# A change to a kernel

A Trainium2 kernel in raw Bass. Each change is traced through the code before it is run; then its result is given, and at the end why.

## The inputs

From the reference program:

~~~python
kernel_name = 'mk_conv_attn_hybrid_d2_conv_nchw128_a54a5c'
~~~

The reference program's inputs, by name, type and shape:

~~~text
x: float32 [8, 128, 64, 64]
L0_conv_pos_proj_w: float32 [128, 128]
L0_conv_local_w: float32 [128, 1, 3, 3]
L0_conv_W_in: float32 [4, 128, 648]
L0_conv_conv_w: float32 [4, 4, 384]
L0_conv_A_log: float32 [4, 8]
L0_conv_dt_bias: float32 [4, 8]
L0_conv_Dp: float32 [4, 8]
L0_conv_norm_w: float32 [4, 256]
L0_conv_W_out: float32 [4, 256, 128]
L0_conv_se_w1: float32 [5, 2]
L0_conv_se_b1: float32 [2]
L0_conv_se_w2: float32 [2, 5]
L0_conv_se_b2: float32 [5]
L0_conv_proj_w: float32 [128, 640]
L0_conv_gn_gamma: float32 [128]
L0_conv_gn_beta: float32 [128]
L1_attn_Wq: float32 [128, 128]
L1_attn_bq: float32 [128]
L1_attn_Wk: float32 [128, 128]
L1_attn_bk: float32 [128]
L1_attn_Wv: float32 [128, 128]
L1_attn_bv: float32 [128]
L1_ffn_router_w: float32 [128, 8]
L1_ffn_router_b: float32 [8]
L1_ffn_expert_w: float32 [8, 128, 128]
L1_ffn_expert_b: float32 [8, 128]
~~~

## The kernel

This version passes the check below. Parts that the changes do not touch are left out, as marked.

~~~python
from contextlib import ExitStack
import numpy as np
import concourse.bass as bass
from concourse import mybir
F32 = mybir.dt.float32
BF16 = mybir.dt.bfloat16
ALU = mybir.AluOpType
ACT = mybir.ActivationFunctionType
AX = mybir.AxisListType
P = 128
NB = 8
HW = 64
L = HW * HW
NBR = 4
DIN, DS, NH, HD = 256, 64, 8, 32
TAPS = 4
XT = 3
Q = 128
UT = 2 * Q
ROWS = UT // HW
NG = L // UT
BG = 2
BU = BG * NBR
ROWF = HW + 6
SLABS = HW // ROWS
HEAD = 4
# ... lines 27 to 31 left out
CONVS = NG * NBR + 2
SILUS = NG * NBR + 1
AHEAD = 2 * NG * NBR + 1
# ... lines 35 to 42 left out
def hybrid_kernel(nc, a):
    with ExitStack() as ctx:
        def sb(name, shape, dt=F32):
            return ctx.enter_context(nc.sbuf_tensor(name, shape, dt))
        def sem(name):
            return ctx.enter_context(nc.semaphore(name))
        ident = sb("ident", [P, P])
        upto = sb("upto", [P, P])
        after = sb("after", [P, P])
# ... lines 52 to 71 left out
        at = {}
# ... lines 73 to 84 left out
        ust = [[sb(f"ust{p}{i}", [P, UT]) for i in range(NBR)] for p in range(2)]
        pre = [sb(f"pre{i}", [P, XT, 3 + UT]) for i in range(2)]
        past = [sb(f"past{i}", [P, XT, 3]) for i in range(NBR)]
        acc = [arena[:, i * XT * UT:(i + 1) * XT * UT].rearrange("c (t n) -> c t n", t=XT) for i in range(2)]
# ... lines 89 to 95 stand in the diff
        xd = [sb(f"xd{i}", [P, 2, DIN]) for i in range(2)]
        state = [sb(f"state{i}", [P, 2, DIN]) for i in range(NBR)]
        hd = [arena[:, 3584 + i * UT:3584 + (i + 1) * UT] for i in range(2)]
# ... lines 99 to 114 left out
        wd = [sb(f"wd{i}", [P, 2 * NBR, 2, NH]) for i in range(2)]
        cum = [sb(f"cum{i}", [P, UT], BF16) for i in range(2)]
        cr = sb("cr", [96, UT])
        sums = sb("sums", [P, 8])
# ... lines 119 to 125 left out
        factor_step = sem("factor_step")
# ... lines 127 to 142 left out
        C = slice(DS, P)
        def bank(name, n=1):
            return ctx.enter_context(nc.psum_tensor(name, [P, 512 * n], F32))
        px = bank("px", 2)
        pz = bank("pz")
        pd = bank("pd", 2)
        py = bank("py")
        pt = bank("pt")
        pyt = bank("pyt")
        XS = XT * UT
        def local_out(q):
            return (px[:, 0:TT], px[:, TT:2 * TT], pd[:, 0:TT])[q]
        x_tile_in = [sem("x_tile_in0"), sem("x_tile_in1")]
        pool_set, image_begun, row_added, local_step, fuse_step, norm_step = (sem(n) for n in
            ("pool_set", "image_begun", "row_added", "local_step", "fuse_step", "norm_step"))
        weights_in, pos_mm, params_scaled, selectors_made, a_step, image_in = (sem(n) for n in
            ("weights_in", "pos_mm", "params_scaled", "selectors_made", "a_step", "image_in"))
        xp_ready, local_ready, out_stored, abs_ready, log_step = (sem(n) for n in
            ("xp_ready", "local_ready", "out_stored", "abs_ready", "log_step"))
        poly_step, part_step, past_kept, tap_step, y3_ready, decay_rows_mm = (sem(n) for n in
            ("poly_step", "part_step", "past_kept", "tap_step", "y3_ready", "decay_rows_mm"))
        decay_ready, sums_act, desc_mm, se_step, se_nonlin = (sem(n) for n in
            ("decay_ready", "sums_act", "desc_mm", "se_step", "se_nonlin"))
        se_ready, gn_step, group_mm, group_rsqrt, affine_ready, gelu_ready = (sem(n) for n in
            ("se_ready", "gn_step", "group_mm", "group_rsqrt", "affine_ready", "gelu_ready"))
        local_mm, x1_ready, kv_step, logits_mm, logits_step, gate_step, gates_exp = (sem(n) for n in
            ("local_mm", "x1_ready", "kv_step", "logits_mm", "logits_step", "gate_step", "gates_exp"))
        gates_ready, gates_turned, gates_copied = (sem(n) for n in
            ("gates_ready", "gates_turned", "gates_copied"))
        staged, wd_ready, hd_ready, y4_ready = (sem(n) for n in
            ("staged", "wd_ready", "hd_ready", "y4_ready"))
        dt_mm, cum_mm, x_mm, bc_mm, pairs_mm, decay_mm = (sem(n) for n in
            ("dt_mm", "cum_mm", "x_mm", "bc_mm", "pairs_mm", "decay_mm"))
        power_stored = [sem("power_stored0"), sem("power_stored1")]
        power_copied, powers_in, factors_ready, factors_stored, branch_normed = (sem(n) for n in
            ("power_copied", "powers_in", "factors_ready", "factors_stored", "branch_normed"))
        sums_dve, sums_step = sem("sums_dve"), sem("sums_step")
        factor_in = [sem("factor_in0"), sem("factor_in1")]
        y_mm, state_mm, z_mm, out_mm, proj_mm = (sem(n) for n in
# ... lines 182 to 189 stand in the diff
            ("proj_copied", "squares_ready", "rstd_ready", "k_ready", "q_ready", "xst_ready"))
        ln_ready, half_ready, quarter_ready, x_copied, x_tap0, bc_tap0 = (sem(n) for n in
            ("ln_ready", "half_ready", "quarter_ready", "x_copied", "x_tap0", "bc_tap0"))
        dtx_ready, lna_ready, cum_ready, acc_ready, xbc_ready, mix_ready = (sem(n) for n in
            ("dtx_ready", "lna_ready", "cum_ready", "acc_ready", "xbc_ready", "mix_ready"))
        xd0_ready, xd1_ready, state_ready, y_taken, zg_ready, fused_ready = (sem(n) for n in
            ("xd0_ready", "xd1_ready", "state_ready", "y_taken", "zg_ready", "fused_ready"))
        centered, normed, kv_summed, x2_ready, weighed, out_ready = (sem(n) for n in
            ("centered", "normed", "kv_summed", "x2_ready", "weighed", "out_ready"))
        def head_start(eng, guards):
            for guard in guards:
                eng.sem_inc(guard, HEAD)
# ... lines 202 to 226 left out
        def _(sp):
# ... lines 228 to 231 left out
            def image(b, following):
# ... lines 233 to 244 left out
                for r in range(4 * NBR):
# ... lines 246 to 248 left out
                    sp.dma_start(factor_rows[r % 2], factor_dram[i:i + 1, q * L // 4:(q + 1) * L // 4]
                                 .broadcast_to([P, L // 4])).then_inc(factor_in[r % 2], 16)
# ... lines 251 to 265 left out
            with sp.Fori(0, NB - 1) as b:
                image(b, a["x"][bass.ds(b + 1, 1)].rearrange("o c n -> (o c) n"))
            image(NB - 1, a["x"][0])
# ... lines 269 to 275 stand in the diff
            pool.memset(mhalf[:], -0.5).then_inc(pool_set, 1)
            pool.wait_ge(weights_in, 16 * len(loads))
            pool.wait_ge(pool_set, 1)
            def stage(b, g, i, p):
# ... lines 280 to 282 left out
                ins.then_inc(staged, 1)
            def add_rows(rows):
                n = HW if rows == slice(0, HW) else ROWS
                pool.tensor_tensor(interior[:, rows, 0:HW], br[4][:, rows, :],
                                   pos[:, 0, rows].unsqueeze(2).broadcast_to([P, n, HW]), ALU.add).then_inc(row_added, 1)
# ... lines 288 to 296 left out
            with pool.Fori(0, NB) as b:
                pool.wait_ge(xp_ready, (b + 1) * SLABS)
                pool.tensor_tensor(sv[:], epsy[:], epsy[:], ALU.mult).then_inc(image_begun, 1)
                for i in range(NBR):
# ... lines 301 to 305 left out
                    ins.then_inc(staged, 1)
                pool.wait_ge(cum_exp, HEAD + b * (NG + 1) + 1)
                pool.tensor_tensor(wd[0][:, :, 1, :], ec[0][:, 0, :].rearrange("c (u h) -> c u h", h=NH),
                                       wd[0][:, :, 0, :], ALU.mult).then_inc(wd_ready, 1)
                def gate_outputs(n, k):
                    pool.wait_ge(y_taken, HEAD + n + 1)
# ... lines 312 to 314 left out
                    pool.wait_ge(out_mm, HEAD + n - 1)
                    pool.tensor_tensor(y4[k % 2][:], carried[:], zg[k % 2][:], ALU.mult).then_inc(y4_ready, 1)
                def body(gg, head):
# ... lines 318 to 333 stand in the diff
                        dec = ec[p][:, 1, (j * NBR + i) * NH:(j * NBR + i + 1) * NH]
                        pool.tensor_tensor(
                            hd[j].rearrange("c (h d) -> c h d", h=NH),
                            state[i][:, j, :].rearrange("c (h d) -> c h d", h=NH),
                            dec.unsqueeze(2).broadcast_to([P, NH, HD]), ALU.mult).then_inc(hd_ready, 1)
                    for k in range(BU):
                        i, p = k % NBR, k // NBR
                        n, m = u + k, c + 2 * k
                        decay_state(0, m)
                        if k > 0 or not head:
# ... lines 344 to 350 stand in the diff
                                stage(b, g2 + p + 1, q, 1 - p)
                        if i == 3:
                            pool.wait_ge(cum_exp, HEAD + g17 + p + 2)
                            pool.wait_ge(xd0_ready, HEAD + n - 3)
                            pool.wait_ge(xd1_ready, HEAD + n - 3)
                            w = 1 - p
                            pool.tensor_tensor(
                                wd[w][:, :, 1, :], ec[w][:, 0, :].rearrange("c (u h) -> c u h", h=NH),
                                wd[w][:, :, 0, :], ALU.mult).then_inc(wd_ready, 1)
# ... lines 360 to 366 left out
                with pool.Fori(0, L // (2 * P)) as s2:
                    e = pool.snap(b * (L // P) + s2 * 2)
                    rows = bass.ds(s2 * ROWS, ROWS)
                    for h in range(2):
# ... lines 371 to 377 left out
                        pool.wait_ge(quarter_ready, HEAD + e + h - 1)
                        pool.tensor_tensor(half_sum[h], mix[h][:, 0:4, :], mix[h][:, 4:8, :], ALU.add).then_inc(half_ready, 1)
# ... lines 380 to 384 left out
        def _(pe):
            mm = nc.tensor.matmul
# ... lines 387 to 390 left out
            mm(pyt[:, 0:HW], pos_w[DS:P, :], pos_t[DS:P, :], start=True, stop=True).then_inc(pos_mm, 1)
# ... lines 392 to 414 left out
            with pe.Fori(0, NB) as b:
                pe.wait_ge(xp_ready, (b + 1) * SLABS)
                pe.wait_ge(staged, HEAD + (b * (NG + 1) + 1) * NBR)
                project_steps(0)
                pe.wait_ge(lna_ready, HEAD + b * (NG + 1) + 1)
                sum_decays(0)
                pe.wait_ge(cum_exp, HEAD + b * (NG + 1) + 1)
                pe.wait_ge(cum_ready, HEAD + b * (NG + 1) + 1)
                project_x(0, 0, (0, 1), x_mm)
                project_x(0, 0, (2,), bc_mm)
                def decays(k, j, g, q):
                    p, i = k // NBR % 2, k % NBR
                    pe.wait_ge(cum_ready, HEAD + g + k // NBR + 1)
                    pe.wait_ge(ebuf_ready, HEAD + q)
                    part = cum[p][:, j * Q:(j + 1) * Q]
                    for half in range(2):
                        r = i * NH + half * 4
                        mm(pd[:, half * 512:(half + 1) * 512], part,
                           minus[:, r:r + 4, :].unsqueeze(3).broadcast_to([P, 4, 32, 4]),
                           start=True, stop=False, skip_group_check=True)
                        for h in range(4):
                            ins = mm(pd[:, half * 512 + h * Q:half * 512 + (h + 1) * Q],
# ... lines 437 to 447 stand in the diff
                       skip_group_check=True).then_inc(pairs_mm, 1)
                def spread_decays(k):
                    p, i = k // NBR % 2, k % NBR
                    for half in range(2):
                        r = i * NH + half * 4
                        ins = mm(pz[:, half * UT:(half + 1) * UT],
# ... lines 454 to 456 left out
                decays(0, 0, b * (NG + 1), b * AHEAD)
                spread_decays(0)
                pe.wait_ge(x_copied, HEAD + b * (CONVS + 1) + 1)
# ... lines 460 to 466 stand in the diff
                project_x(2, 0, (2,), bc_mm)
                def project_out(i, n, k):
                    pe.wait_ge(squared, HEAD + n + 1)
                    for t in range(2):
                        for q in range(4):
                            mm(px[q * 32:(q + 1) * 32, 0:HW], ones[:, 0:32], squares[:, t, q * HW:(q + 1) * HW],
                               start=(t == 0), stop=(t == 1), skip_group_check=True)
                    for t in range(2):
                        ins = mm(px[:, UT:2 * UT], w_out[:, i, t, :], y4[k % 2][:, t, :], start=(t == 0), stop=(t == 1),
                                 skip_group_check=True)
                    ins.then_inc(out_mm, 1)
                def body(gg, head):
                    u, c = pe.snap(b * (NG * NBR) + gg * BU), pe.snap(b * (NG * NBR * 2) + gg * 2 * BU)
                    x, g17 = pe.snap(b * CONVS + gg * BU), pe.snap(b * (NG + 1) + gg * BG)
                    us, a_ = pe.snap(b * ((NG + 1) * NBR) + gg * BU), pe.snap(b * AHEAD + gg * 2 * BU)
                    v_, xl = pe.snap(b * SILUS + gg * BU), pe.snap(b * (CONVS + 1) + gg * BU)
                    def project_x_ahead(k):
                        pe.wait_ge(staged, HEAD + us + k + 4)
                        pe.wait_ge(x_copied, HEAD + xl + k + 3)
                        pe.wait_ge(branch_copied, HEAD + u + k - 1)
                        project_x((k + 3) % NBR, ((k + 3) // NBR) % 2, (0, 1), x_mm)
                    def add_state(k, j, m):
                        pe.wait_ge((xd0_ready, xd1_ready)[j], HEAD + u + k + 1)
# ... lines 490 to 496 stand in the diff
                        pe.wait_ge((xd0_ready, xd1_ready)[j], HEAD + u + k + 1)
                        if j == 0:
                            pe.wait_ge(y_taken, HEAD + u + k)
                        pe.wait_ge(state_ready, HEAD + m)
                        for h in range(NH):
                            at = (h // 4) * UT + j * Q
                            mm(py[(h % 4) * HD:(h % 4 + 1) * HD, at:at + Q], xd[j][:, 0, h * HD:(h + 1) * HD],
                               mix[j][:, h, :], start=True, stop=True, skip_group_check=True)
                        for half in range(2):
                            at = half * UT + j * Q
                            ins = mm(pyt[:, at:at + Q], state[k % NBR][C, j, half * P:(half + 1) * P],
                                     xbc[k % 2][C, 2, j * Q:(j + 1) * Q], start=True, stop=True, skip_group_check=True)
                        ins.then_inc(y_mm, 1)
                    def gate(k, n):
                        pe.wait_ge(decay_ready, HEAD + n + 1)
                        p, i = k // NBR, k % NBR
                        for t in range(2):
                            ins = mm(pz[:, t * UT:(t + 1) * UT], w_in[:, i, t * P:(t + 1) * P], ust[p][i][:],
                                     start=True, stop=True, skip_group_check=True)
                        ins.then_inc(z_mm, 1)
                    for k in range(BU):
# ... lines 518 to 524 stand in the diff
                            pe.wait_ge(state_ready, HEAD + m)
                            project_steps(1 - p)
                            project_x_ahead(k)
                        if i == 3:
                            pe.wait_ge(lna_ready, HEAD + g17 + p + 2)
                            pe.wait_ge(bc_copied, HEAD + x + k + 3)
                            pe.wait_ge(state_ready, HEAD + m)
                            sum_decays(1 - p)
                        outputs(k, 0, m)
                        if i == 2:
                            pe.wait_ge(dtx_ready, HEAD + g17 + p + 2)
                        if i == 3:
                            pe.wait_ge(cum_exp, HEAD + g17 + p + 2)
                            pe.wait_ge(part_step, (g17 + p + 1) * 5 + 2)
                        add_state(k, 0, m)
                        gate(k, n)
# ... lines 541 to 547 stand in the diff
                        spread_decays(k + 1)
                        if k > 0 or not head:
                            pe.wait_ge(x_copied, HEAD + xl + k + 4)
                            project_out((k - 1) % NBR, n - 1, k - 1)
                        pe.wait_ge(bc_copied, HEAD + x + k + 3)
                        pe.wait_ge(state_ready, HEAD + m + 2)
# ... lines 554 to 562 left out
                pe.wait_ge(bc_copied, HEAD + (b + 1) * CONVS)
                pe.wait_ge(state_ready, HEAD + (b + 1) * (2 * NG * NBR))
                pe.wait_ge(ebuf_ready, HEAD + (b + 1) * AHEAD)
# ... lines 566 to 588 left out
                mm(pt[:, 8:10], group_avg[:], gst[:, 2:4], start=True, stop=True).then_inc(group_mm, 1)
                def tile(buf, t):
                    return buf[:, bass.ds(t * TT, TT)]
                def norm_tokens(pass_):
                    with pe.Fori(0, NT // 2) as tp:
                        for h in range(2):
# ... lines 595 to 603 left out
                            mm((pz, py)[h][:], mean_w[:], tile(brf[0], t), start=True, stop=True).then_inc(mean_mm, 1)
                    with pe.Fori(0, NT // 2) as tp:
                        for h in range(2):
                            t = tp * 2 + h
                            e = (b * 2 + pass_) * NT + t
                            pe.wait_ge(ln_ready, HEAD + e - 1)
                            pe.wait_ge(squares_ready, HEAD + e + 1)
                            mm((pt, pyt)[h][:], mean_w[:], tile(brf[2], t), start=True, stop=True).then_inc(var_mm, 1)
                norm_tokens(0)
                with pe.Fori(0, NT // 2) as tp:
                    for h in range(2):
# ... lines 615 to 618 left out
                        mm(px[:, h * TT:(h + 1) * TT], wqkv[:, 2, :], tile(brf[1], t), start=True, stop=True).then_inc(kv_mm, 1)
                with pe.Fori(0, NT // 2) as tp:
                    for h in range(2):
                        t = tp * 2 + h
                        pe.wait_ge(q_ready, HEAD + b * NT + t - 1)
                        mm((pz, py)[h][:], wqkv[:, 0, :], tile(brf[1], t), start=True, stop=True).then_inc(q_mm, 1)
# ... lines 625 to 646 left out
                def combine(h, e, s):
                    pe.wait_ge(quarter_ready, HEAD + e + 1)
# ... lines 649 to 663 left out
                        combine(h, e + h - 2, s2 * 2 + h - 2)
                for h in range(2):
                    combine(h, e0 + L // P - 2 + h, L // P - 2 + h)
# ... lines 667 to 673 stand in the diff
            af(sel[:], selbase[:], ACT.Copy)
            af(sel_rows[:], selbase[:].unsqueeze(2).broadcast_to([96, 32, HD]), ACT.Copy)
            for p in range(2):
                for j in range(2):
                    af(cum[p][96:P, j * Q:(j + 1) * Q].rearrange("r (s q) -> r s q", q=4),
                       ident[96:P, 96:P].unsqueeze(2).broadcast_to([32, 32, 4]), ACT.Copy)
            af(minus[0:96, :, :], selbase[:].unsqueeze(2).broadcast_to([96, 32, 32]), ACT.Copy, scale=-1.0)
            af(minus[96:P, :, :], after[96:P, 96:P].unsqueeze(1).broadcast_to([32, 32, 32]), ACT.Copy,
               scale=NEVER).then_inc(selectors_made, 1)
            af(par("A"), par("A"), ACT.Exp).then_inc(a_step, 1)
            def step_sizes(q):
                act.wait_ge(dtx_ready, HEAD + q + 1)
                act.wait_ge(lna_ready, HEAD + q)
# ... lines 687 to 689 left out
                af(dte[:, 2, :], dte[:, 1, :], ACT.Exp, scale=-1.0).then_inc(dt_exp, 1)
            def decay_factors(q, p):
                act.wait_ge(cum_mm, HEAD + q + 1)
                act.wait_ge(part_step, q * 5 + 2)
                af(ec[p][:].rearrange("c a n -> c (a n)"), px[:, XS + GC:XS + 3 * GC], ACT.Exp).then_inc(cum_exp, 1)
            def copy_x(k, i, xl, xn, vn):
                act.wait_ge(x_mm, HEAD + xl + 1)
                act.wait_ge(acc_ready, HEAD + xn - 1)
                o = pre[k % 2]
                af(o[:, 0:2, 0:3], past[i][:, 0:2, :], ACT.Copy)
                af(o[:, 0:2, 3:3 + UT], px[:, 0:2 * UT].rearrange("c (t n) -> c t n", t=2), ACT.Copy).then_inc(x_copied, 1)
                act.wait_ge(xbc_ready, HEAD + vn - 1)
# ... lines 702 to 705 left out
                af(past[i][:, 0:2, :], o[:, 0:2, UT:UT + 3], ACT.Copy).then_inc(past_kept, 1)
            def copy_bc(k, i, b, xn, vn):
                act.wait_ge(bc_mm, HEAD + xn + b + 1)
                act.wait_ge(acc_ready, HEAD + xn - 1)
                o = pre[k % 2]
                af(o[:, 2, 0:3], past[i][:, 2, :], ACT.Copy)
                af(o[:, 2, 3:3 + UT], px[:, 2 * UT:3 * UT], ACT.Copy).then_inc(bc_copied, 1)
                act.wait_ge(xbc_ready, HEAD + vn - 1)
                act.wait_ge(bc_copied, HEAD + xn + 1)
                af(acc[k % 2][:, 2, :], o[:, 2, 0:UT], ACT.Copy, scale=conv_w[:, i, 2, 0:1]).then_inc(bc_tap0, 1)
                af(past[i][:, 2, :], o[:, 2, UT:UT + 3], ACT.Copy).then_inc(past_kept, 1)
            def conv_tanh(k, xn, vn):
                act.wait_ge(acc_ready, HEAD + xn + 1)
                act.wait_ge(xbc_ready, HEAD + vn)
                af(th[:], acc[k % 2], ACT.Tanh).then_inc(conv_tanh_ready, 1)
            def copy_b(k, xn):
                act.wait_ge(xbc_ready, HEAD + xn + 1)
                af(bt[k % 2][C, :], xbc[k % 2][0:DS, 2, :], ACT.Copy).then_inc(bt_ready, 1)
            with act.Fori(0, NB) as b:
                act.wait_ge(out_stored, HEAD + b * 16 * (L // (2 * P)))
                step_sizes(b * (NG + 1))
                act.wait_ge(hd_ready, HEAD + b * (NG * NBR * 2))
                decay_factors(b * (NG + 1), 0)
                xl = act.snap(b * (CONVS + 1))
                copy_x(0, 0, xl, b * CONVS, b * SILUS)
                copy_bc(0, 0, b, b * CONVS, b * SILUS)
                conv_tanh(0, b * CONVS, b * SILUS)
                copy_x(1, 1, xl + 1, b * CONVS + 1, b * SILUS + 1)
                copy_bc(1, 1, b, b * CONVS + 1, b * SILUS + 1)
# ... lines 735 to 744 stand in the diff
                    af(ebuf[:].rearrange("c h t -> c (h t)"), pd[:], ACT.Exp).then_inc(ebuf_ready, 1)
                decay_exp(b * (NG * NBR * 2), b * AHEAD)
                copy_tokens(0, b * (NG * NBR), b * (NG * NBR * 2), b * AHEAD)
                conv_tanh(1, b * CONVS + 1, b * SILUS + 1)
                copy_x(2, 2, xl + 2, b * CONVS + 2, b * SILUS + 2)
                def square(k, n):
                    act.wait_ge(y4_ready, HEAD + n + 1)
                    act.wait_ge(out_mm, HEAD + n)
                    af(squares[:], y4[k % 2][:], ACT.Square, scale=DIN ** -0.5).then_inc(squared, 1)
                def store_branch(i, k, n, g, pairs):
                    act.wait_ge(out_mm, HEAD + n + 1)
                    act.wait_ge(power_stored[k % 2], HEAD + pairs * 16)
                    af(power[k % 2][:], px[:, 0:HW], ACT.Copy).then_inc(power_copied, 1)
# ... lines 758 to 761 left out
                def spread_exp(k, n, v_):
                    act.wait_ge(decay_rows_mm, HEAD + v_ + 1)
                    act.wait_ge(y_taken, HEAD + n - 1)
                    af(decay[k % 2][:].rearrange("c t n -> c (t n)"), pz[:], ACT.Exp).then_inc(decay_ready, 1)
                def body(gg, head):
                    u, c = act.snap(b * (NG * NBR) + gg * BU), act.snap(b * (NG * NBR * 2) + gg * 2 * BU)
                    x, a_ = act.snap(b * CONVS + gg * BU), act.snap(b * AHEAD + gg * 2 * BU)
                    v_, xl_ = act.snap(b * SILUS + gg * BU), act.snap(b * (CONVS + 1) + gg * BU)
                    g17 = act.snap(b * (NG + 1) + gg * BG)
                    g2 = gg * BG if head else act.snap(gg * BG)
                    half_u = act.snap(b * (NG * NBR // 2) + gg * (BU // 2))
                    for k in range(BU):
# ... lines 774 to 780 left out
                        if i == 3:
                            act.wait_ge(hd_ready, HEAD + m - 6)
# ... lines 783 to 788 left out
                        act.wait_ge(y4_ready, HEAD + n - 1)
# ... lines 790 to 821 left out
                with act.Fori(0, NT // 2) as tp:
                    for h in range(2):
# ... lines 824 to 826 left out
                        af(tile(brf[1], t), px[:, h * TT:(h + 1) * TT], ACT.Copy).then_inc(proj_copied, 1)
# ... lines 828 to 831 left out
                def norm_tokens(pass_):
# ... lines 833 to 838 left out
                    with act.Fori(0, NT // 2) as tp:
                        for h in range(2):
# ... lines 841 to 843 left out
                            af(tile(brf[2], t), (pt, pyt)[h][:], ACT.Ln, bias=eps[:, 0:1]).then_inc(ln_ready, 1)
                    with act.Fori(0, NT // 2) as tp:
                        for h in range(2):
                            t = tp * 2 + h
                            e = (b * 2 + pass_) * NT + t
                            act.wait_ge(ln_ready, HEAD + e + 1)
                            af(tile(brf[2], t), tile(brf[2], t), ACT.Exp, scale=-0.5).then_inc(rstd_ready, 1)
# ... lines 851 to 868 left out
                for t in range(NT):
                    act.wait_ge(gates_turned, b * NT + t + 1)
                    af(brf[2][0:NE, t * TT:(t + 1) * TT], (pt, pyt)[t % 2][0:NE, :], ACT.Copy).then_inc(gates_copied, 1)
                with act.Fori(0, L // (2 * P)) as s2:
                    e = act.snap(b * (L // P) + s2 * 2)
                    for h in range(2):
                        act.wait_ge(expert_mm, HEAD + e + h - 1)
                        af(xst[h], brf[1][:, bass.ds(s2 * (2 * P) + h * P, P)], ACT.Copy).then_inc(xst_ready, 1)
# ... lines 877 to 883 stand in the diff
            v.memset(eps[:], LN_EPS)
            v.memset(eps4[:], 4 * GN_EPS)
            v.memset(branch_sums[:], 0.0)
            dve.wait_ge(weights_in, 16 * len(loads))
            dve.wait_ge(pos_mm, 1)
            for r in range(9):
                v.tensor_scalar(local_diag[:, r, :], ident[:], local_w[:, r:r + 1], None, ALU.mult)
# ... lines 891 to 903 left out
            def step_bias(q):
                dve.wait_ge(dt_mm, HEAD + q + 1)
                dve.wait_ge(dt_exp, HEAD + q)
                v.tensor_tensor(dtx[:].rearrange("c (j n) -> c j n", j=2),
                                    px[:, XS:XS + GC].rearrange("c (j n) -> c j n", j=2),
                                    par("dtb").unsqueeze(1).broadcast_to([P, 2, NBR * NH]), ALU.add).then_inc(dtx_ready, 1)
            def softplus(q, p, r):
                steps = len(LOG1P)
                e = dte[:, 2, :]
                if r == 0:
                    dve.wait_ge(dt_exp, HEAD + q + 1)
# ... lines 915 to 919 left out
                elif r == steps:
                    dve.wait_ge(poly_step, (q + 1) * steps)
                    v.tensor_tensor(wd[p][:, :, 0, :], dtp[:].rearrange("c (u h) -> c u h", h=NH),
                                    dte[:, 0, :].rearrange("c (u h) -> c u h", h=NH), ALU.add).then_inc(log_step, 1)
# ... lines 924 to 930 left out
                else:
                    dve.wait_ge(log_step, q * 2 + 2)
                    v.tensor_copy(lna3[:].rearrange("c j (a n) -> c j a n", a=3),
                                  lna[:].rearrange("c (j n) -> c j n", j=2).unsqueeze(2).broadcast_to([P, 2, 3, 32])
                                  ).then_inc(lna_ready, 1)
            SOFTPLUS = len(LOG1P) + 3
            def split_sums(q, p, r):
# ... lines 938 to 951 left out
                else:
                    dve.wait_ge(part_step, q * 5 + 5)
                    v.tensor_copy(cum[p][64:96, :], cr[64:96, :]).then_inc(cum_ready, 1)
            def convolve(k, i, b, xn, r, t):
                if r > 1:
                    dve.wait_ge(tap_step, xn * (XT * (TAPS - 2)) + (r - 2) * XT + t + 1)
                elif t < 2:
                    dve.wait_ge(x_tap0, HEAD + xn + b + 1)
                else:
                    dve.wait_ge(bc_tap0, HEAD + xn + 1)
                o = acc[k % 2][:, t, :]
                ins = v.scalar_tensor_tensor(o, pre[k % 2][:, t, r:r + UT], conv_w[:, i, t, r:r + 1], o, ALU.mult, ALU.add)
                if r < TAPS - 1:
                    ins.then_inc(tap_step, 1)
                elif t == XT - 1:
                    ins.then_inc(acc_ready, 1)
            def silu(k, b, xn, m):
                dve.wait_ge(conv_tanh_ready, HEAD + xn + b + 1)
                dve.wait_ge(y_mm, HEAD + m)
                dve.wait_ge(bt_ready, HEAD + xn - 1)
                v.scalar_tensor_tensor(xbc[k % 2].rearrange("c t n -> c (t n)"),
                                           th[:].rearrange("c t n -> c (t n)"), 1.0,
                                           acc[k % 2].rearrange("c t n -> c (t n)"), ALU.add, ALU.mult).then_inc(xbc_ready, 1)
            with dve.Fori(0, NB) as b:
                for i in range(NBR):
# ... lines 977 to 980 left out
                    softplus(b * (NG + 1), 0, r)
                for r in range(5):
                    split_sums(b * (NG + 1), 0, r)
                for r in range(1, TAPS):
                    for t in range(XT):
                        convolve(0, 0, b, b * CONVS, r, t)
                silu(0, b, b * SILUS, b * (NG * NBR * 2))
                for r in range(1, TAPS):
                    for t in range(XT):
                        convolve(1, 1, b, b * CONVS + 1, r, t)
                def take_outputs(i, k, n):
                    dve.wait_ge(y_mm, HEAD + 2 * n + 2)
                    dve.wait_ge(y3_ready, n)
# ... lines 994 to 996 left out
                    for t in range(2):
                        ins = v.scalar_tensor_tensor(inside[:, t, :], xbc[k % 2][:, t, :], skip[:, i, t:t + 1],
                                                     py[:, t * UT:(t + 1) * UT], ALU.mult, ALU.add)
                    ins.then_inc(y_taken, 1)
                def body(gg, head):
# ... lines 1002 to 1020 stand in the diff
                        v.scalar_tensor_tensor(mix[j][:], ebuf[:], 1.0, gm[j][:].unsqueeze(1).broadcast_to([P, NH, P]),
                                               ALU.min, ALU.mult).then_inc(mix_ready, 1)
                    def update_state(i, j, m):
                        dve.wait_ge(state_mm, HEAD + m + 1)
                        dve.wait_ge(hd_ready, HEAD + m + 1)
                        v.tensor_tensor(state[i][C, 1 - j, :], hd[j][C, :], px[C, XS:XS + DIN], ALU.add).then_inc(state_ready, 1)
# ... lines 1027 to 1036 stand in the diff
                                split_sums(g17 + p + 1, 1 - p, t)
                            convolve(k + 2, (k + 2) % NBR, b, x + k + 2, 1, t)
                        if i == 3:
                            split_sums(g17 + p + 1, 1 - p, 3)
                        if i == 2:
# ... lines 1042 to 1047 stand in the diff
                        update_state(i, 0, m)
                        for t in range(XT):
                            if i == 2:
                                softplus(g17 + p + 1, 1 - p, 1 + t)
                            convolve(k + 2, (k + 2) % NBR, b, x + k + 2, 2, t)
                        if i == 2:
                            softplus(g17 + p + 1, 1 - p, 4)
                        update_state(i, 1, m + 1)
                        for t in range(XT):
# ... lines 1057 to 1076 left out
                dve.wait_ge(bt_ready, HEAD + (b + 1) * SILUS)
                dve.wait_ge(conv_tanh_ready, HEAD + (b + 1) * CONVS)
# ... lines 1079 to 1102 left out
                v.tensor_scalar(se[:, 0:5], pt[:, 0:5], 1.0 / (P * L), None, ALU.mult).then_inc(se_step, 1)
# ... lines 1104 to 1151 left out
                v.tensor_scalar(gst[:, 6:7], pt[:, 9:10], GN_EPS, None, ALU.add).then_inc(norm_step, 1)
# ... lines 1153 to 1167 left out
                def norm_tokens(pass_):
# ... lines 1169 to 1176 left out
                    with dve.Fori(0, NT // 2) as tp:
                        for h in range(2):
                            t = tp * 2 + h
                            e = (b * 2 + pass_) * NT + t
                            dve.wait_ge(rstd_ready, HEAD + e + 1)
# ... lines 1182 to 1204 left out
                v.tensor_tensor(g3[1], pz[:, 0:NS * NE].rearrange("c (s e) -> c s e", e=NE),
                                    par("rb").unsqueeze(1).broadcast_to([P, NS, NE]), ALU.add).then_inc(logits_step, 1)
# ... lines 1207 to 1209 left out
                v.tensor_tensor(g3[2], g3[1], gmx[:, 0, :].unsqueeze(2).broadcast_to([P, NS, NE]), ALU.subtract).then_inc(logits_step, 1)
# ... lines 1211 to 1239 left out
                def weigh(h, e, s):
                    dve.wait_ge(gates_ready, b + 1)
                    dve.wait_ge(expert_mm, HEAD + e + 1)
                    dve.wait_ge(half_ready, HEAD + e - 1)
                    gate = gates[:, 0, s, :] if isinstance(s, int) else gates[:, 0, bass.ds(s, 1), :].rearrange("c o e -> c (o e)")
                    v.tensor_tensor(mix[h][:], (px, pd)[h][:].rearrange("c (e n) -> c e n", e=NE),
                                    gate.unsqueeze(2).broadcast_to([P, NE, P]), ALU.mult).then_inc(weighed, 1)
                def quarter(h, e):
                    dve.wait_ge(half_ready, HEAD + e + 1)
                    dve.wait_ge(comb_mm, HEAD + e - 1)
                    v.tensor_tensor(quarter_sum[h], half_sum[h][:, 0:2, :], half_sum[h][:, 2:4, :],
                                    ALU.add).then_inc(quarter_ready, 1)
# ... lines 1252 to 1318 left out
~~~

## The check

Each version is built for the chip and then run in the instruction-level simulator with its race detector on. The run must end, and the outputs must be finite and agree with the reference within bounds. A version can fail by a data race, a semaphore race, a deadlock, NaN or inf, wrong values, a read of memory that it has not written, or a refusal by the build. The simulator fills memory that was never written with NaN and refuses most reads of bytes that still belong to an earlier tile.

## Change 1, to the kernel above

~~~diff
--- before.py
+++ after.py
@@ -89,7 +89,7 @@
         th = sb("th", [P, XT, UT])
         xbc = [arena[:, i * XT * UT:(i + 1) * XT * UT].rearrange("c (t n) -> c t n", t=XT) for i in range(2, 4)]
         bt = [arena[:, 3072 + i * UT:3072 + (i + 1) * UT] for i in range(2)]
-        xtok = [sb(f"xtok{i}", [P, XT + 1, P]) for i in range(2)]
+        btok = [sb(f"btok{i}", [P, DS]) for i in range(2)]
         ebuf = sb("ebuf", [P, NH, P])
         gm = [sb(f"gm{i}", [P, P]) for i in range(2)]
         mix = [sb(f"mix{i}", [P, NH, P]) for i in range(2)]
@@ -182,8 +182,8 @@
             ("y_mm", "state_mm", "z_mm", "out_mm", "proj_mm"))
         mean_mm, var_mm, kv_mm, q_mm, expert_mm, comb_mm = (sem(n) for n in
             ("mean_mm", "var_mm", "kv_mm", "q_mm", "expert_mm", "comb_mm"))
-        dt_exp, cum_exp, bc_copied, conv_tanh_ready, bt_ready, xtok_ready = (sem(n) for n in
-            ("dt_exp", "cum_exp", "bc_copied", "conv_tanh_ready", "bt_ready", "xtok_ready"))
+        dt_exp, cum_exp, bc_copied, conv_tanh_ready, bt_ready, btok_ready = (sem(n) for n in
+            ("dt_exp", "cum_exp", "bc_copied", "conv_tanh_ready", "bt_ready", "btok_ready"))
         gm_ready, ebuf_ready, squared, tz_ready, branch_copied = (sem(n) for n in
             ("gm_ready", "ebuf_ready", "squared", "tz_ready", "branch_copied"))
         proj_copied, squares_ready, rstd_ready, k_ready, q_ready, xst_ready = (sem(n) for n in
@@ -269,7 +269,7 @@
             sp.wait_ge(out_stored, HEAD + NB * 16 * (L // (2 * P)))
         @block.gpsimd
         def _(pool):
-            head_start(pool, (staged, wd_ready, hd_ready, y4_ready, half_ready, xd1_ready))
+            head_start(pool, (staged, wd_ready, hd_ready, y4_ready, half_ready))
             pool.memset(ones[:], 1.0)
             pool.memset(mean_w[:], 1.0 / P)
             pool.memset(epsy[:], 4e-5)
@@ -318,16 +318,6 @@
                     u, c = pool.snap(b * (NG * NBR) + gg * BU), pool.snap(b * (NG * NBR * 2) + gg * 2 * BU)
                     a_ = pool.snap(b * AHEAD + gg * 2 * BU)
                     g17, g2 = pool.snap(b * (NG + 1) + gg * BG), gg * BG if head else pool.snap(gg * BG)
-                    def scale_tokens(m, t):
-                        pool.wait_ge(xtok_ready, HEAD + t + 1)
-                        pool.wait_ge(wd_ready, HEAD + g17 + p + 1)
-                        pool.wait_ge(y_mm, HEAD + m - 1)
-                        pool.tensor_tensor(
-                            xd[1][:].rearrange("c q (h d) -> c q h d", h=NH),
-                            xtok[1][:, 0:2, :].rearrange("c a (h d) -> c (a h) d", d=HD)
-                            .unsqueeze(1).broadcast_to([P, 2, NH, HD]),
-                            wd[p][:, NBR + i, :, :].unsqueeze(3).broadcast_to([P, 2, NH, HD]),
-                            ALU.mult).then_inc(xd1_ready, 1)
                     def decay_state(j, m):
                         pool.wait_ge(cum_exp, HEAD + g17 + p + 1)
                         pool.wait_ge(state_ready, HEAD + (m - 1 if j == 0 else m))
@@ -344,7 +334,6 @@
                             gate_outputs(n - 1, k - 1)
                         if i == 0:
                             pool.wait_ge(z_mm, HEAD + n)
-                        scale_tokens(m + 1, a_ + 2 * k + 1)
                         decay_state(1, m + 1)
                         if i < 2:
                             for q in (2 * i, 2 * i + 1):
@@ -437,11 +426,13 @@
                                      sel[:, r + h:r + h + 1].broadcast_to([96, P]), part[0:96, :],
                                      start=False, stop=(h == 3), skip_group_check=True)
                     ins.then_inc(decay_mm, 1)
-                def turn_and_pair(k, j, v_, q):
+                def turn_and_pair(k, j, v_, q, n):
                     pe.wait_ge(xbc_ready, HEAD + v_ + k + 1)
-                    pe.wait_ge(xtok_ready, HEAD + q)
-                    for t in range(XT):
+                    pe.wait_ge(btok_ready, HEAD + q)
+                    pe.wait_ge((xd1_ready, xd0_ready)[j], HEAD + n)
+                    for t in range(2):
                         nc.tensor.transpose(pt[:, t * P:(t + 1) * P], xbc[k % 2][:, t, j * Q:(j + 1) * Q], ident[:])
+                    nc.tensor.transpose(pt[:, 2 * P:2 * P + DS], xbc[k % 2][0:DS, 2, j * Q:(j + 1) * Q], ident[0:DS, 0:DS])
                     pe.wait_ge(bt_ready, HEAD + v_ + k + 1)
                     mm(pt[:, XT * P:XT * P + P], bt[k % 2][C, j * Q:(j + 1) * Q],
                        xbc[k % 2][C, 2, j * Q:(j + 1) * Q], start=True, stop=True,
@@ -460,7 +451,7 @@
                 project_x(1, 0, (0, 1), x_mm)
                 pe.wait_ge(bc_copied, HEAD + b * CONVS + 1)
                 project_x(1, 0, (2,), bc_mm)
-                turn_and_pair(0, 0, b * SILUS, b * AHEAD)
+                turn_and_pair(0, 0, b * SILUS, b * AHEAD, b * (NG * NBR))
                 pe.wait_ge(x_copied, HEAD + b * (CONVS + 1) + 2)
                 project_x(2, 0, (0, 1), x_mm)
                 pe.wait_ge(bc_copied, HEAD + b * CONVS + 2)
@@ -490,7 +481,7 @@
                         pe.wait_ge(state_ready, HEAD + m)
                         if j == 0:
                             pe.wait_ge(bc_copied, HEAD + x + k + 3)
-                        mm(px[C, XS:XS + DIN], xtok[j][:, 2, 0:DS], xd[j][:, 1, :], start=True, stop=True,
+                        mm(px[C, XS:XS + DIN], btok[j][:], xd[j][:, 1, :], start=True, stop=True,
                                skip_group_check=True).then_inc(state_mm, 1)
                     def outputs(k, j, m):
                         pe.wait_ge(mix_ready, HEAD + m + 1)
@@ -518,7 +509,7 @@
                         n, m = u + k, c + 2 * k
                         p, i = k // NBR, k % NBR
                         decays(k, 1, g17, a_ + 2 * k + 1)
-                        turn_and_pair(k, 1, v_, a_ + 2 * k + 1)
+                        turn_and_pair(k, 1, v_, a_ + 2 * k + 1, n + 1)
                         if i == 2:
                             pe.wait_ge(staged, HEAD + us + NBR * (p + 2))
                             pe.wait_ge(bc_copied, HEAD + x + k + 3)
@@ -541,7 +532,7 @@
                         if i != 2:
                             project_x_ahead(k)
                         decays(k + 1, 0, g17, a_ + 2 * k + 2)
-                        turn_and_pair(k + 1, 0, v_, a_ + 2 * k + 2)
+                        turn_and_pair(k + 1, 0, v_, a_ + 2 * k + 2, n + 1)
                         add_state(k, 1, m + 1)
                         outputs(k, 1, m + 1)
                         pe.wait_ge(zg_ready, HEAD + n + 1)
@@ -667,7 +658,7 @@
         @block.scalar
         def _(act):
             af = nc.scalar.activation
-            head_start(act, (rstd_ready, ln_ready, dt_exp, cum_exp, bc_copied, conv_tanh_ready, bt_ready, xtok_ready, ebuf_ready,
+            head_start(act, (rstd_ready, ln_ready, dt_exp, cum_exp, bc_copied, conv_tanh_ready, bt_ready, btok_ready, ebuf_ready,
                              squared, tz_ready, decay_ready, branch_copied, power_copied, proj_copied, squares_ready, k_ready,
                              q_ready, xst_ready, x_copied, x_tap0, bc_tap0))
             act.wait_ge(weights_in, 16 * len(loads))
@@ -735,10 +726,8 @@
                 copy_b(0, b * SILUS)
                 def copy_tokens(j, n, m, q):
                     act.wait_ge(pairs_mm, HEAD + q + 1)
-                    act.wait_ge((xd0_ready, xd1_ready)[j], HEAD + n)
-                    act.wait_ge(gm_ready, HEAD + m - 1)
                     act.wait_ge(state_mm, HEAD + m - 1)
-                    af(xtok[j][:].rearrange("c t n -> c (t n)"), pt[:], ACT.Copy).then_inc(xtok_ready, 1)
+                    af(btok[j][:], pt[:, 2 * P:2 * P + DS], ACT.Copy).then_inc(btok_ready, 1)
                 def decay_exp(m, q):
                     act.wait_ge(decay_mm, HEAD + q + 1)
                     act.wait_ge(mix_ready, HEAD + m)
@@ -877,7 +866,7 @@
         @block.vector
         def _(dve):
             v = nc.vector
-            head_start(dve, (quarter_ready, dtx_ready, lna_ready, cum_ready, acc_ready, xbc_ready, mix_ready, xd0_ready, state_ready,
+            head_start(dve, (quarter_ready, dtx_ready, lna_ready, cum_ready, acc_ready, xbc_ready, mix_ready, xd0_ready, xd1_ready, state_ready,
                              gm_ready, y_taken, branch_normed, zg_ready, fused_ready, centered, normed, kv_summed, x2_ready, weighed,
                              out_ready))
             v.memset(xp[:], 0.0)
@@ -1002,19 +991,19 @@
                     u, c = dve.snap(b * (NG * NBR) + gg * BU), dve.snap(b * (NG * NBR * 2) + gg * 2 * BU)
                     x, a_ = dve.snap(b * CONVS + gg * BU), dve.snap(b * AHEAD + gg * 2 * BU)
                     g17, v_ = dve.snap(b * (NG + 1) + gg * BG), dve.snap(b * SILUS + gg * BU)
-                    def scale_tokens(k, m, q):
+                    def scale_tokens(k, j, m, q):
                         p, i = k // NBR, k % NBR
-                        dve.wait_ge(xtok_ready, HEAD + q + 1)
+                        dve.wait_ge(btok_ready, HEAD + q + 1)
+                        v.tensor_tensor(gm[j][:], pt[:, XT * P:(XT + 1) * P], upto[:], ALU.mult).then_inc(gm_ready, 1)
                         dve.wait_ge(wd_ready, HEAD + g17 + p + 1)
                         dve.wait_ge(y_mm, HEAD + m - 1)
                         v.tensor_tensor(
-                            xd[0][:].rearrange("c q (h d) -> c q h d", h=NH),
-                            xtok[0][:, 0:2, :].rearrange("c a (h d) -> c (a h) d", d=HD)
+                            xd[j][:].rearrange("c q (h d) -> c q h d", h=NH),
+                            pt[:, 0:2 * P].rearrange("c (h d) -> c h d", d=HD)
                             .unsqueeze(1).broadcast_to([P, 2, NH, HD]),
-                            wd[p][:, i, :, :].unsqueeze(3).broadcast_to([P, 2, NH, HD]), ALU.mult).then_inc(xd0_ready, 1)
+                            wd[p][:, j * NBR + i, :, :].unsqueeze(3).broadcast_to([P, 2, NH, HD]),
+                            ALU.mult).then_inc((xd0_ready, xd1_ready)[j], 1)
                     def mix_pairs(j, m, q):
-                        dve.wait_ge(xtok_ready, HEAD + q + 1)
-                        v.tensor_tensor(gm[j][:], xtok[j][:, XT, :], upto[:], ALU.mult).then_inc(gm_ready, 1)
                         dve.wait_ge(ebuf_ready, HEAD + q + 1)
                         dve.wait_ge(gm_ready, HEAD + m + 1)
                         dve.wait_ge(y_mm, HEAD + m - 1)
@@ -1027,10 +1016,10 @@
                     for k in range(BU):
                         n, m = u + k, c + 2 * k
                         p, i = k // NBR, k % NBR
+                        scale_tokens(k, 0, m, a_ + 2 * k)
                         if k > 0 or not head:
                             take_outputs((k - 1) % NBR, k - 1, n - 1)
                         mix_pairs(0, m, a_ + 2 * k)
-                        scale_tokens(k, m, a_ + 2 * k)
                         silu(k + 1, b, v_ + k + 1, m)
                         for t in range(XT):
                             if i == 3:
@@ -1042,6 +1031,7 @@
                             step_bias(g17 + p + 1)
                         if i == 3:
                             split_sums(g17 + p + 1, 1 - p, 4)
+                        scale_tokens(k, 1, m + 1, a_ + 2 * k + 1)
                         mix_pairs(1, m + 1, a_ + 2 * k + 1)
                         if i == 2:
                             softplus(g17 + p + 1, 1 - p, 0)
~~~

### Trace

1. The diff, hunk by hunk.
- `xtok` [P,4,P] x2 becomes `btok` [P,64] x2, so SBUF shrinks.
- `xtok_ready` becomes `btok_ready`.
- Pool's head start drops `xd1_ready`. Pool's `scale_tokens` and its call go.
- `turn_and_pair` gains `n`, a wait on `(xd1_ready, xd0_ready)[j]`, and a [64,128] transpose into `pt[:,256:320]`. Three call sites change.
- `add_state` reads `btok[j]`.
- ACT's head start is renamed. `copy_tokens` loses the xd and `gm_ready` waits and copies only 64 columns.
- DVE's head start gains `xd1_ready`. DVE's `scale_tokens` takes `j`, reads `pt`, and writes `gm[j]` and `xd[j]`. `mix_pairs` loses the gm write.
- The j=0 call moves ahead of `take_outputs`. A j=1 call precedes `mix_pairs(1)`.

2. Names and counts. `xd1_ready` was incremented by Pool alone. It is now incremented by DVE alone, with HEAD=4 on DVE. `btok_ready` has ACT as its only incrementer. Each semaphore keeps one ordered source. The left-out lines cannot be searched for an alias of `xtok`.

3. Operands. The DVE gm product takes `pt[:,384:512]` (PSUM) and `upto` (SBUF). The xd product takes `pt[:,0:256]` (PSUM) and `wd` (SBUF). Each has one PSUM tensor input, as the Trainium skill's PSUM page requires. For xd the `pt` operand is [P,8,32] broadcast to [P,2,8,32], and `wd` is broadcast to [P,2,8,32] too. The old view `c a (h d) -> c (a h) d` gave the same head order. `wd[p][:, j*NBR+i]` equals the old `i` for j=0 and the old `NBR+i` for j=1.

4. The narrower transpose. Input rows 0:64 against `ident[0:DS,0:DS]` give [128,64] in columns 256:320. The old `xtok[j][:,2,0:DS]` was exactly that part. Columns 320:384 are no longer written. The readers take 0:256, 256:320 and 384:512, so the hole is never read. The later pair matmul has `start=True` and clears bits but not data, and nothing accumulates there.

5. Can PE overwrite `pt` under a reader? Unit n, j=0 writes it. Then `turn_and_pair(k,1,...,n+1)` waits for `xd0_ready >= HEAD+n+1`, which is the xd0 product of unit n. The gm read sits before it on DVE's FIFO queue. ACT's read is covered by `btok_ready >= HEAD+q`. Next, `turn_and_pair(k+1,0,...,n+1)` waits for `xd1_ready >= HEAD+n+1`, unit n's second half. At the start of image 0 the wait is HEAD+0. For image 1 it is HEAD+64, and 64 units were counted. The extra turn at q=128 has no DVE reader, only ACT's copy, and AHEAD=129 counts it.

6. Do ACT and DVE collide on `pt`? ACT copies after `pairs_mm`, and DVE starts after `btok_ready >= HEAD+q+1`. The next ACT copy needs a new `pairs_mm`, which needs the xd wait of step 5. So the two engines take turns on that bank.

7. Write-after-read on `btok` and `xd`. `btok[j]` is read only by `add_state`, and `copy_tokens` keeps `state_mm >= HEAD+m-1`, i.e. state index m-2, the same j. `xd[j]` is read by both `outputs` and `add_state`. DVE waits `y_mm >= HEAD+m-1` for the first. For the second, `btok_ready` carries the `state_mm` wait. In the printed lines `gm[j]` is read only by `mix_pairs` on DVE. PE's `outputs` for m-2 waited on that mix before issuing the turn that leads to this `btok_ready`.

8. `wd` reuse. Pool rewrites `wd[1-p]` at i=3 after `xd0_ready` and `xd1_ready >= HEAD+n-3`. With n=3 in a later image b this is 64b+3-3=64b, all earlier units. With n=7 it is 4, units 0 to 3. The j=1 reader moved from Pool to DVE, and this wait already names `xd1_ready`. DVE's own `softplus` writes to `wd` follow its reads on the same queue.

9. Waits lost with Pool's block: `btok`/`xtok`, `wd_ready`, `y_mm`. The next Pool work is `decay_state(1)`, whose `hd[1]` reader is DVE's update, covered by `state_ready >= HEAD+m`. Then `stage` rewrites `ust[1-p]`. Its last reader is the gate of unit n-1, and `z_mm >= HEAD+n` at i=0 covers that one. Neither leans on the lost waits.

10. Deadlock, first half. PE's turn(k,1) needs DVE's scale(k,0), which is now first in DVE's iteration k. That needs `btok_ready` for (k,0), whose turn was issued in PE iteration k-1, `y_mm` for (k-1,0), and `wd_ready`. At k=4, `wd_ready` comes from Pool at k=3. Pool there needs `y_taken` of unit 2, taken in DVE iteration 3, and `state_ready` from update(3,0), also iteration 3. At k=0 of an image's first body the prologue supplies `wd`. Moving the scale ahead of `take_outputs(k-1)` makes no cycle.

11. Deadlock, second half. PE's turn(k+1,0) now needs DVE's scale(k,1), which follows silu(k+1) and the r=1 taps of convolve(k+2). Could ACT's copies for k+2 sit behind `copy_tokens` for (k+1,0)? ACT's order is left out, but PE's `add_state(k,0)` waits `bc_copied >= HEAD+x+k+3` and `project_x_ahead(k)` waits `x_copied >= HEAD+xl+k+3`, both ahead of turn(k+1,0). The passing order on ACT must therefore put those copies first. silu(k+1) was already needed by turn(k+1,0). At i=2, `step_bias` needs `project_steps`, issued earlier on PE. At i=3, `split_sums` needs `sum_decays`, also earlier. DVE reaches scale(k,1) before update(k,0), and PE has no earlier wait on that update.

12. `ebuf`. `decay_exp` for (k,1) needs mix(k,0), ahead of scale(k,1). For (k+1,0) it needs mix(k,1), ahead of scale(k+1,0). These chains run forward.

13. Neighbours on PE. The B transpose uses array rows 0:64, and the following pair matmul uses rows 64:128 (`bt[...][C]`). Both write the same bank `pt`, all quadrants, disjoint columns. The Trainium skill's PSUM page says writes from different row tiles into one bank and quadrant can collide, and PE queue order alone does not exclude it. Before, a 128-row transpose stood next to that matmul. The intervening `bt_ready` wait names ACT's copy, not the transpose. On silicon this is a real exposure. No bytes overlap and one engine issues both, so whether the check's detector flags it cannot be settled from the printed lines.

14. After the loop PE reuses `pt`. The only late reader is ACT's copy at q=128, as before. DVE's last read (xd1 of unit 63) precedes the extra turn through its new wait.

15. Weighing. Values, shapes, counts and cross-engine ordering hold. The riskiest new access is DVE reading `pt` directly. It is closed by `pe.wait_ge((xd1_ready, xd0_ready)[j], HEAD + n)` and by `dve.wait_ge(btok_ready, HEAD + q + 1)`. What remains is the row-tile adjacency of step 13, which would show as a bank conflict if modelled, and an unseen `xtok` alias. A pass is expected.

Verdict before the run: it passes the check (chance of passing: 79 in 100).

### Result

The version failed with a data race.

~~~text
PsumBankConflict: PSUM bank conflict (core 0): PE WRITE(pt) and the earlier PE WRITE(pt) both use PSUM bank 6, partitions 0-31, and nothing orders them: the earlier instruction is PE instruction #35 and engine PE is only synchronized with PE instructions through #32. PSUM collision: two Tensor Engine matmuls from different row tiles (stationary operands at SBUF partitions 0 and 64, tiling mode 64x128) write the same PSUM bank quadrant (partitions 0-127 and 0-127) without ordering. The PE array runs different row tiles of one tiling mode concurrently; on trn2 this is NRT error 1004 (PSUM_COLLISION) at 4 or more fp32 columns per matmul and silently wrong sums at 1-2 columns.
Prior Instruction I-1062 :  PE Matmult out=[dt.float32@pt_set+256:[[512, 128], [1, 64]]] in=[dt.float32@ident_set:[[128, 64], [1, 64]], dt.float32@arena_set+2048:[[4096, 64], [1, 128]]] start_tensor_calc=True stop_tensor_calc=True is_transpose=True tile_size=(64, 128) tile_position=(0, 0) 
Current Instruction I-1064 :  PE Matmult wait:S[bt_ready]>=R[PE_tmp_1051] out=[dt.float32@pt_set+384:[[512, 128], [1, 128]]] in=[dt.float32@arena_set+264192:[[4096, 64], [1, 128]], dt.float32@arena_set+265216:[[4096, 64], [1, 128]]] start_tensor_calc=True stop_tensor_calc=True tile_size=(64, 128) tile_position=(64, 0)  update:S[pairs_mm]++1
~~~

## Trying a fix

Step 13 found it: I-1062, the B transpose into `pt` from column 256, runs at tile position (0, 0); I-1064, the pair matmul from column 384, at (64, 0). `bt_ready` orders neither. The repair needs one row tile; a 128-row B transpose restores that at every call.

~~~diff
--- before.py
+++ after.py
@@ -431,7 +431,6 @@
                     pe.wait_ge(btok_ready, HEAD + q)
                     pe.wait_ge((xd1_ready, xd0_ready)[j], HEAD + n)
-                    for t in range(2):
+                    for t in range(XT):
                         nc.tensor.transpose(pt[:, t * P:(t + 1) * P], xbc[k % 2][:, t, j * Q:(j + 1) * Q], ident[:])
-                    nc.tensor.transpose(pt[:, 2 * P:2 * P + DS], xbc[k % 2][0:DS, 2, j * Q:(j + 1) * Q], ident[0:DS, 0:DS])
                     pe.wait_ge(bt_ready, HEAD + v_ + k + 1)
                     mm(pt[:, XT * P:XT * P + P], bt[k % 2][C, j * Q:(j + 1) * Q],
~~~

All three transposes span 128 rows again, the neighbour that the pair matmul had in the passing kernel. Columns 256:320 still hold B for `btok`; 320:384 are written but unread. No count or space changes. The direct DVE reads of `pt` and the moved `xd1_ready` stay, and the early failure may hide a race or deadlock there. The xd and `btok_ready` waits cover those reads as recounted, so a pass is likely. Chance of passing: 84 in 100.

The patched version failed with a data race.

~~~text
RaceCondition: Single-core race (core 0)
WRITE(arena) without proper synchronization with prior op READ(arena) which is DVE instruction #101, but this WRITE is only synchronized with DVE instructions through #98.
Prior Instruction I-6138 : DVE TensorScalarPtr out=[dt.float32@inside_set:[[512, 128], [1, 256]]] in=[dt.float32@arena_set+1536:[[4096, 128], [1, 256]], dt.float32@skip_set:[[8, 128], [1, 1]], dt.float32@py_set:[[512, 128], [1, 256]]] op0=AluOpType.mult reverse0=False op1=AluOpType.add reverse1=False apply_transpose=False is_tensor_scalar_addr=False is_scalar_tensor_tensor=True is_tensor_tensor_scan=False negate_second_output=False 
[cut]
~~~

### A second try, on top of the first

The bank conflict is gone; a second fault that it hid now shows. The cut message does not print the write. DVE instruction #101, I-6138, reads `arena` from 1536, which is `xbc[0]`, in `take_outputs`. In iteration k that call reads `xbc[(k - 1) % 2]`, and `silu(k + 1, ...)` rewrites the same buffer, so it is likely the write. Before change 1, `mix_pairs(0, ...)` issued the `gm` product after `take_outputs` and waited on its `gm_ready`, which covered those reads. The hoisted `scale_tokens(k, 0, ...)` puts that product before them, so the wait covers DVE only through #98, likely that product. A repair must order the reads before `silu`. Unit n-1 brings `y_taken` to HEAD + n; waiting for it there keeps the hoist. The j=1 call crosses no such read.

~~~diff
--- before.py
+++ after.py
@@ -1019,4 +1019,5 @@
                         if k > 0 or not head:
                             take_outputs((k - 1) % NBR, k - 1, n - 1)
+                            dve.wait_ge(y_taken, HEAD + n)
                         mix_pairs(0, m, a_ + 2 * k)
                         silu(k + 1, b, v_ + k + 1, m)
~~~

The increment of `y_taken` rides on the last product of `take_outputs`, so the wait covers both reads of `xbc` before `silu` writes. Its count, HEAD + n, comes from an instruction already issued on DVE, so it can close no cycle. No other count and no space changes. Another ordering that leaned on the old place of the `gm` product, in lines left out, could still show; none is seen in the printed ones. Chance of passing: 80 in 100.

The patched version passed the check.

The runs confirm both orderings: after the first patch the conflict no longer stops the check, and with the `y_taken` wait the version passes; it was not run on a chip. Both faults are cured. The first try's "needs one row tile" is false: a wait on the transpose would also do, and the pair matmul stays a 64-row tile. Naming #98 guesses at left-out lines. The message does not print the write; that it is `silu`'s is read from the printed lines, and the pass with the wait bears it out. The narrowed transpose is given up.

## Why change 1 failed

The Trainium skill's PSUM page and the message decide the first fault: different row tiles of one tiling mode may not write one bank and quadrant unordered, whatever their columns. The 128-row transpose protected these lines before. A chip is exposed too: the page measured error 1004 at 4 or more fp32 columns, and these writes have 64 and 128. This pair on a chip: not run.

The second run shows another rule: a rewrite on the same engine needs a wait that stands for the earlier read's completion, or an explicit drain between them; a wait on a product issued before that read does not serve.

The trace in hindsight. Step 13 found the exact pair, the bank, the row tiles and the reason `bt_ready` does not help, then set it aside: "No bytes overlap and one engine issues both, so whether the check's detector flags it cannot be settled". Both grounds are true but carry no weight: the rule goes by bank and quadrant, and step 13 had itself said that queue order does not exclude the collision. The slices `[0:DS, 2, ...]` and `[C, ...]`, side by side with output in `pt`, were enough to show the collision, and so to weigh against a pass.

Step 4 judged the narrower transpose only by which columns are read later, and did not ask which array rows it occupies. Step 15 then let a known exposure weigh less than the closed ordering checks.

The trace also missed the ordering that the change drops on DVE, which the first message hid and the second run reported. Step 9 looked only at waits lost with Pool's block, and step 10 judged the move ahead of `take_outputs` only for a cycle. Step 8 let queue order alone stand for DVE's `softplus` writes to `wd` after its reads; the second run shows that the check does not accept that ground, though it reported no race there. Asking what each remaining wait still stands for would have shown that `gm_ready` no longer covers those reads. The patched version's `y_taken` wait does.

To carry over. When a transpose or matmul is cut to fewer than 128 contraction rows, compare its row tile with neighbouring matmuls into the same PSUM bank and quadrant. Two different row tiles of one tiling mode that write there need an order between them, such as a wait that covers the first one's completion, whatever columns they write. When an instruction that signals a semaphore is moved earlier, recheck every access that its wait used to cover, on its own engine too.
